# Score, adjacency and feature loads moved from the gpsimd DMA queue to the sync queue, with the attention steps of pass 2 scheduled nine chunks later

A Trainium2 kernel in raw Bass, reviewed for correctness before it was run.

## The reference

~~~python
import numpy as np
import jax
import jax.numpy as jnp
def _softmax(x, axis=-1):
    return jax.nn.softmax(x, axis=axis)
def _gelu(x):
    return jax.nn.gelu(x, approximate=True)
def _silu(x):
    return jax.nn.silu(x)
def _sigmoid(x):
    return jax.nn.sigmoid(x)
def _layernorm(x, axis=-1, eps=1e-05):
    m = jnp.mean(x, axis=axis, keepdims=True)
    v = jnp.var(x, axis=axis, keepdims=True)
    return (x - m) / jnp.sqrt(v + eps)
def _scatter_add(tgt, idx, src, axis=0):
    return tgt.at[idx].add(src)
def _segment_sum(src, seg, n):
    return jax.ops.segment_sum(src, seg, n)
kernel_name = 'mk_adj_preln_d2_adj_r2_15b897'
def setup_inputs(seed: int=0):
    np.random.seed(seed)
    _w = jnp.asarray
    def _rec_inputs():
        import jax
        import jax.numpy as jnp
        _gk = jax.random.key(seed)
        x = -0.001547 + 1.001 * jax.random.normal(jax.random.fold_in(_gk, 1), (64, 128, 128), jnp.float32)
        _a = jax.random.bernoulli(jax.random.fold_in(_gk, 2), 0.125, (64, 128, 128))
        _a = jnp.logical_or(_a, jnp.swapaxes(_a, -1, -2))
        _a = jnp.logical_or(_a, jnp.eye(128, dtype=bool))
        adj = _a.astype(jnp.int32)
        return (x, adj)
    x, adj = _rec_inputs()
    def _L0_gnn_setup():
        import jax, jax.numpy as jnp
        import numpy as np
        EPS = 1e-05
        NEG = jnp.float32(-9000000000000000.0)
        def _leaky(z):
            return jnp.where(z >= 0, z, 0.01 * z)
        key = jax.random.key(seed)
        ks = jax.random.split(key, 12)
        B, N, d_in, d_hid, d_out = (4, 256, 128, 128, 128)
        d_mid = d_in // 2
        s = lambda fan: 1.0 / np.sqrt(fan)
        inp = {'x': jax.random.normal(ks[0], (B, N, d_in), dtype=jnp.float32), 'A_init': jax.random.randint(ks[1], (B, N, N), 0, 2, dtype=jnp.int32), 'W1': jax.random.normal(ks[2], (d_mid, d_in), dtype=jnp.float32) * s(d_in), 'b1': jnp.zeros((d_mid,), dtype=jnp.float32), 'g1': jnp.ones((d_mid,), dtype=jnp.float32), 'be1': jnp.zeros((d_mid,), dtype=jnp.float32), 'W2': jax.random.normal(ks[3], (1, d_mid), dtype=jnp.float32) * s(d_mid), 'b2': jnp.zeros((1,), dtype=jnp.float32), 'Wg': jax.random.normal(ks[4], (d_hid, d_in), dtype=jnp.float32) * s(d_in), 'bg': jnp.zeros((d_hid,), dtype=jnp.float32), 'gg': jnp.ones((d_hid,), dtype=jnp.float32), 'beg': jnp.zeros((d_hid,), dtype=jnp.float32), 'Wt': jax.random.normal(ks[5], (d_out, d_in + d_hid), dtype=jnp.float32) * s(d_in + d_hid), 'bt': jnp.zeros((d_out,), dtype=jnp.float32)}
        return inp
    _L0_gnn_all = _L0_gnn_setup()
    _L0_gnn_in = {k: v for k, v in _L0_gnn_all.items() if k in ('W1', 'b1', 'g1', 'be1', 'W2', 'b2', 'Wg', 'bg', 'gg', 'beg', 'Wt', 'bt')}
    del _L0_gnn_all
    def _L1_gnn_setup():
        import jax, jax.numpy as jnp
        import numpy as np
        B, N, F_IN, F_OUT = (8, 1024, 128, 128)
        ALPHA = 0.2
        NEG_INF = -9000000000000000.0
        key = jax.random.key(seed)
        k1, k2, k3, k4 = jax.random.split(key, 4)
        mag = 0.1
        inputs = jax.random.normal(k1, (B, N, F_IN), dtype=jnp.float32)
        adj = jax.random.randint(k2, (B, N, N), 0, 2, dtype=jnp.int32)
        W = jax.random.uniform(k3, (F_IN, F_OUT), dtype=jnp.float32, minval=-mag, maxval=mag)
        a = jax.random.uniform(k4, (2 * F_OUT, 1), dtype=jnp.float32, minval=-mag, maxval=mag)
        return {'inputs': inputs, 'adj': adj, 'W': W, 'a': a}
    _L1_gnn_all = _L1_gnn_setup()
    _L1_gnn_in = {k: v for k, v in _L1_gnn_all.items() if k in ('W', 'a')}
    del _L1_gnn_all
    return {'x': x, 'adj': adj, 'L0_gnn_W1': _L0_gnn_in['W1'], 'L0_gnn_b1': _L0_gnn_in['b1'], 'L0_gnn_g1': _L0_gnn_in['g1'], 'L0_gnn_be1': _L0_gnn_in['be1'], 'L0_gnn_W2': _L0_gnn_in['W2'], 'L0_gnn_b2': _L0_gnn_in['b2'], 'L0_gnn_Wg': _L0_gnn_in['Wg'], 'L0_gnn_bg': _L0_gnn_in['bg'], 'L0_gnn_gg': _L0_gnn_in['gg'], 'L0_gnn_beg': _L0_gnn_in['beg'], 'L0_gnn_Wt': _L0_gnn_in['Wt'], 'L0_gnn_bt': _L0_gnn_in['bt'], 'L1_gnn_W': _L1_gnn_in['W'], 'L1_gnn_a': _L1_gnn_in['a']}
def reference(x, adj, L0_gnn_W1, L0_gnn_b1, L0_gnn_g1, L0_gnn_be1, L0_gnn_W2, L0_gnn_b2, L0_gnn_Wg, L0_gnn_bg, L0_gnn_gg, L0_gnn_beg, L0_gnn_Wt, L0_gnn_bt, L1_gnn_W, L1_gnn_a):
    import jax
    import jax.numpy as jnp
    def _L0_gnn_ref(x, A_init, W1, b1, g1, be1, W2, b2, Wg, bg, gg, beg, Wt, bt):
        import jax, jax.numpy as jnp
        import numpy as np
        EPS = 1e-05
        NEG = jnp.float32(-9000000000000000.0)
        def _leaky(z):
            return jnp.where(z >= 0, z, 0.01 * z)
        D = jnp.abs(x[:, :, None, :] - x[:, None, :, :])
        h = jnp.einsum('bijc,oc->bijo', D, W1) + b1
        m = jnp.mean(h, axis=(0, 1, 2))
        v = jnp.mean((h - m) ** 2, axis=(0, 1, 2))
        h = (h - m) / jnp.sqrt(v + EPS) * g1 + be1
        h = _leaky(h)
        s = jnp.einsum('bijo,uo->biju', h, W2)[..., 0] + b2[0]
        s = jnp.where(A_init > 0, s, NEG)
        A = jax.nn.softmax(s, axis=-1)
        y = jnp.einsum('bij,bjc->bic', A, x)
        y = y @ Wg.T + bg
        mg = jnp.mean(y, axis=(0, 1))
        vg = jnp.mean((y - mg) ** 2, axis=(0, 1))
        y = (y - mg) / jnp.sqrt(vg + EPS) * gg + beg
        y = _leaky(y)
        out = jnp.concatenate([x, y], axis=2) @ Wt.T + bt
        return out
    def _L1_gnn_ref(inputs, adj, W, a):
        import jax, jax.numpy as jnp
        import numpy as np
        B, N, F_IN, F_OUT = (8, 1024, 128, 128)
        ALPHA = 0.2
        NEG_INF = -9000000000000000.0
        h = jnp.einsum('bnf,fo->bno', inputs, W)
        attn_self = h @ a[:F_OUT]
        attn_neigh = h @ a[F_OUT:]
        dense = attn_self + jnp.swapaxes(attn_neigh, 1, 2)
        dense = jnp.where(dense >= 0, dense, ALPHA * dense)
        attention = jnp.where(adj > 0, dense, NEG_INF)
        attention = jax.nn.softmax(attention, axis=1)
        h_prime = jnp.einsum('bnm,bmo->bno', attention, h)
        return jax.nn.elu(h_prime)
    h = jnp.maximum(_layernorm(x, axis=-1), 0.0)
    x = x + _L0_gnn_ref(h, adj, L0_gnn_W1, L0_gnn_b1, L0_gnn_g1, L0_gnn_be1, L0_gnn_W2, L0_gnn_b2, L0_gnn_Wg, L0_gnn_bg, L0_gnn_gg, L0_gnn_beg, L0_gnn_Wt, L0_gnn_bt)
    h = jnp.maximum(_layernorm(x, axis=-1), 0.0)
    x = x + _L1_gnn_ref(h, adj, L1_gnn_W, L1_gnn_a)
    return x
_drawn_inputs = setup_inputs
def setup_inputs(seed=0):
    import zlib
    import numpy as np
    out = dict(_drawn_inputs(seed))
    spreads = {'L0_gnn_b1': (0.0, 0.8),
     'L0_gnn_g1': (1.0, 0.2),
     'L0_gnn_be1': (0.0, 0.405),
     'L0_gnn_bg': (0.0, 0.8),
     'L0_gnn_gg': (1.0, 0.2),
     'L0_gnn_beg': (0.0, 0.1),
     'L0_gnn_bt': (0.0, 0.1)}
    factors = {}
    for name, (base, spread) in spreads.items():
        noise = np.random.default_rng([zlib.crc32(name.encode()), seed]).standard_normal(out[name].shape)
        drawn = base * np.exp(spread * noise) if base else spread * noise
        out[name] = jnp.asarray(drawn.astype(out[name].dtype))
    for name, factor in factors.items():
        out[name] = (out[name] * factor).astype(out[name].dtype)
    return out
~~~

## The kernel before

This version passed the check below.

Parts that the change does not touch are left out, as marked.

~~~python
from contextlib import ExitStack
import numpy as np
import concourse.bass as bass
from concourse import mybir
F32 = mybir.dt.float32
I32 = mybir.dt.int32
ALU = mybir.AluOpType
ACT = mybir.ActivationFunctionType
AX = mybir.AxisListType
B, N, C = 64, 128, 128
MID = 64
EPS = 1e-5
NEG = -9e15
SLOPE0, SLOPE1 = 0.01, 0.2
QUAD = 4
NQ = B // QUAD
PAIRS = float(B * N * N)
BLK = 8
NBLK = N // BLK
WIDE = 1024
BANK = 512
DIAG = 5
LAST = 8
CHUNKS = [[k, NBLK - 2 - k] for k in range(7)] + [[7]]
CHUNKS.insert(DIAG, None)
NCH = len(CHUNKS)
TILES = [2] * LAST + [1]
FLAT = sum(TILES) * BANK
PER = 2 * NCH
ROUNDS = 5
ROUND_END = [1, 3, 5, 7, 8]
SLOTS = 6
RECT = 2
LAG1 = 1
LAG = 3
KEEP = (0, 1, 3, 4, 6, 7)
KEPT = [k for k in range(PER) if k % NCH in KEEP]
PLAIN = [k for k in range(PER) if k % NCH not in KEEP]
NK, NP = len(KEPT), len(PLAIN)
PLAIN_SLOTS = NP // 2
ZRING = 4
LRING = 6
NR = 2 * ROUNDS
ROUND_ENDS = [e + NCH * c for c in range(2) for e in ROUND_END]
def strip(block):
    return BLK * (block + 1), N - BLK * (block + 1)
def two_layers(nc, x, adj, adj_t, w1, w1_tt, wg_t, wt1_t, wt2_t, l1_w, l1_wt, cols, bt_rows,
               ident_in, fold_in, half_in, out):
    flat = nc.dram_tensor("score_rows", [B, FLAT], F32, kind="Internal").ap()
    kept_dram = nc.dram_tensor("kept_products", [NQ, NK, 128, 2 * BANK], F32, kind="Internal").ap()
# ... lines 51 to 54 left out
    with ExitStack() as ctx:
        def sb(name, shape, dt=F32):
            return ctx.enter_context(nc.sbuf_tensor(name, shape, dt))
        def sem(name):
            return ctx.enter_context(nc.semaphore(name))
# ... lines 60 to 106 left out
        psum = ctx.enter_context(nc.psum_tensor("psum", [128, 8, BANK], F32))
# ... lines 108 to 144 left out
        row_ready = sem("row_ready")
        rows_stored = [sem("rows_stored0"), sem("rows_stored1")]
        s_up_clear = sem("s_up_clear")
        s_in = sem("s_in")
        adj_in = sem("adj_in")
        hq_in = sem("hq_in")
        diag_set = sem("diag_set")
        s_half_ready = sem("s_half_ready")
        mask_ready = sem("mask_ready")
        s_sum = sem("s_sum")
        s_masked = sem("s_masked")
# ... lines 156 to 160 left out
        prob_tr_ready = sem("prob_tr_ready")
        mixed = sem("mixed")
        mix_ready = sem("mix_ready")
        y_mm = sem("y_mm")
# ... lines 165 to 183 left out
        def group(g):
            return h_nat[:, 16 * g:16 * g + 16, :]
        def sq_tile(g):
            return diff[g][:, :, :].rearrange("p a (b c) -> p (a b) c", c=C)
# ... lines 188 to 196 left out
        def rounds_before(i, k):
            back = 0
            if k < 0:
                k += PER
                back = 1
            return (i - back) * NR + next(n for n, e in enumerate(ROUND_ENDS) if k <= e) + 1
        def ended(i, k, lag, depth):
            m = k - lag
            if m >= 0:
                return [(i, ROUND_ENDS.index(m))] if m in ROUND_ENDS else []
            return [(i - 1, ROUND_ENDS.index(m + PER))] if depth > 0 and m + PER in ROUND_ENDS else []
        def att_steps(table, i, k, depth):
            found = []
            if k in table and depth > 0:
                found.append((table[k], i - 1))
            if k + PER in table and depth > 1:
                found.append((table[k + PER], i - 2))
            return found
        def att_rest(table):
            return [(table[p], NQ - 2) for p in sorted(table) if p >= PER] + [(table[p], NQ - 1) for p in sorted(table)]
        @block.sync
        def _(sp):
            for g in range(4):
                sp.dma_start(h_nat[:, 16 * g:16 * g + 16, :], x_n[:, 16 * g:16 * g + 16, :]).then_inc(x_in[g], 16)
            def store_rows(i, c):
                sp.wait_ge(row_ready, (i * 2 + c + 1) * ROUNDS)
                dst = flat[bass.ds(i * QUAD + 2 * c, 2), :]
                for q in range(4):
                    sp.dma_start(dst[:, 0:16 * BANK].rearrange("b (r q x) -> b r q x", q=4, x=BANK)[:, :, q, :],
                                 s_row[c][32 * q:32 * q + 2, 0:4, :]).then_inc(rows_stored[c], 16)
                sp.dma_start(dst[:, 16 * BANK:FLAT], s_row[c][0:2, 4, :]).then_inc(rows_stored[c], 16)
            def store_kept(i):
                for n in range(NK):
                    sp.wait_ge(prod_free, chunk_at(i, KEPT[n]) + 1)
                    sp.dma_start(kept_dram[bass.ds(i, 1), n, :, :].rearrange("a p x -> p (a x)"),
                                 kept[n % ZRING][:, :]).then_inc(kept_stored[n % ZRING], 16)
            store_kept(0)
            with sp.Fori(1, NQ) as i:
                store_kept(i)
            for z in range(ZRING):
                sp.wait_ge(kept_stored[z], NQ * NK // ZRING * 16)
            sp.wait_ge(kept_counted, NQ * NK)
            sp.wait_ge(prod_ready[0], NQ * PER)
            def load_kept(i, n, depth):
                if depth > 0 or n >= LRING:
                    back, m = (0, n - LRING) if n >= LRING else (1, n - LRING + NK)
                    sp.wait_ge(round_done, rounds_before(i - back, KEPT[m]))
                sp.dma_start(loaded[n % LRING][:, :],
                             kept_dram[bass.ds(i, 1), n, :, :].rearrange("a p x -> p (a x)"))\
                  .then_inc(kept_in[n % LRING], 16)
            def graphs(i, depth):
                for n in range(NK):
                    if n == 2 and depth > 0:
                        store_rows(i - 1, 0)
                    if n == 8 and depth > 0:
                        store_rows(i - 1, 1)
                    load_kept(i, n, depth)
            graphs(0, 0)
            graphs(1, 1)
            with sp.Fori(2, NQ) as i:
                graphs(i, 2)
            store_rows(NQ - 1, 0)
            store_rows(NQ - 1, 1)
            final["sync"](sp, x_n, out_n, adj_tn, h_nat, h_tr, y_ready)
        @block.gpsimd
        def _(pool):
            nc.gpsimd.memset(minus_half[:, :], -0.5)
            nc.gpsimd.memset(ones[:, :], 1.0)
            nc.gpsimd.memset(w2_rows[:, :], 0.0)
            nc.gpsimd.memset(keep_rows[:, :], 0.0)
            nc.gpsimd.memset(lin_rows[:, :, :], 0.0).then_inc(consts_set, 1)
            nc.gpsimd.memset(s_up[:, :, :], 0.0).then_inc(s_up_clear, 1)
            pool.wait_ge(consts_set, 1)
            for g in range(4):
                pool.wait_ge(var_ready, g + 1)
                nc.gpsimd.tensor_tensor(ln_rstd(g), ln_var(g), minus_half[:, 0:16], ALU.pow).then_inc(rstd_ready, 1)
            pool.wait_ge(stat_var, 1)
            nc.gpsimd.tensor_tensor(sc(11), sc(10), minus_half[:, 0:1], ALU.pow).then_inc(stat_rstd, 1)
            def load_scores(i, first):
                for c in range(2):
                    pool.wait_ge(rows_stored[c], (i + 1) * 5 * 16)
                if not first:
                    pool.wait_ge(s_half_ready, i)
                else:
                    pool.wait_ge(s_up_clear, 1)
                src = flat[bass.ds(i * QUAD, QUAD), :]
                for k, blocks in enumerate(CHUNKS):
                    at = k * WIDE
                    if blocks is None:
                        pool.dma_start(s_dg[:, :, :], src[:, at:at + WIDE].rearrange("b (p j) -> p b j", j=BLK))\
                          .then_inc(s_in, 16)
                        continue
                    for blk in blocks:
                        j0, n = strip(blk)
                        pool.dma_start(s_up[BLK * blk:BLK * blk + BLK, :, j0:N],
                                     src[:, at:at + BLK * n].rearrange("b (p j) -> p b j", j=n))\
                          .then_inc(s_in, 16)
                        at += BLK * n
            def load_graphs(i, first):
                if not first:
                    pool.wait_ge(mask_ready, i)
                    pool.wait_ge(mixed, i)
                pool.dma_start(adj_sb[:, :, :], adj_n[:, bass.ds(i * QUAD, QUAD), :]).then_inc(adj_in, 16)
                pool.dma_start(h_q[:, :, :], h_nat[:, bass.ds(i * QUAD, QUAD), :]).then_inc(hq_in, 16)
            def assemble(i):
                pool.wait_ge(s_in, (i + 1) * 16 * 16)
                if not isinstance(i, int) or i > 0:
                    pool.wait_ge(s_sum, i)
                nc.gpsimd.tensor_tensor(s_all[:, :, :].rearrange("p b (k j) -> p b k j", j=BLK),
                                        s_dg[:, :, :].unsqueeze(2).broadcast_to([N, QUAD, NBLK, BLK]),
                                        half[:, :, :].unsqueeze(1).broadcast_to([N, QUAD, NBLK, BLK]),
                                        ALU.mult).then_inc(diag_set, 1)
                pool.wait_ge(adj_in, (i + 1) * 16)
                if not isinstance(i, int) or i > 0:
                    pool.wait_ge(s_masked, i)
                pool.wait_ge(diag_set, i + 1)
                nc.gpsimd.tensor_tensor(s_all[:, :, :], s_all[:, :, :], s_up[:, :, :], ALU.add)\
                  .then_inc(s_half_ready, 1)
                nc.gpsimd.tensor_scalar(mneg[:, :, :], adj_sb[:, :, :], 0.0, NEG, ALU.is_le, ALU.mult)\
                  .then_inc(mask_ready, 1)
            pool.wait_ge(weights_in, 16 * 12)
            load_graphs(0, True)
            load_scores(0, True)
            assemble(0)
            with pool.Fori(1, NQ) as i:
                load_graphs(i, False)
                load_scores(i, False)
                assemble(i)
            pool.wait_ge(bn2_var, 1)
            nc.gpsimd.tensor_tensor(bag[:, 3:4], bag[:, 2:3], minus_half[:, 0:1], ALU.pow).then_inc(bn2_rstd, 1)
            final["gpsimd"](pool, bt_sb, minus_half)
        @block.scalar
        def _(act):
            for t, src in ((w1_sb, w1), (w1tt_sb, w1_tt), (wg_sb, wg_t), (wt1_sb, wt1_t), (wt2_sb, wt2_t),
                           (l1w_sb, l1_w), (l1wt_sb, l1_wt), (col, cols), (bt_sb, bt_rows),
                           (ident, ident_in), (fold, fold_in)):
                act.dma_start(t[:, :], src).then_inc(weights_in, 16)
            act.dma_start(half[:, :, :], half_in).then_inc(weights_in, 16)
            for g in range(4):
                act.wait_ge(centred, g + 1)
                nc.scalar.activation(sq_tile(g), group(g), ACT.Square).then_inc(squared, 1)
                if g > 0:
                    act.wait_ge(turned, g)
                    nc.scalar.copy(h_tr[:, 16 * g - 16:16 * g, :], tr_tile(g - 1)).then_inc(h_tr_ready, 1)
            act.wait_ge(turned, 4)
            nc.scalar.copy(h_tr[:, 48:64, :], tr_tile(3)).then_inc(h_tr_ready, 1)
            def absolute(phase, i, k):
                n = WIDE if k % NCH != LAST else BANK
                at, slot = diff_place(phase, i, k)
                act.wait_ge(diff_ready[phase], at + 1)
                tile = diff[slot][:, :, 0:n]
                acc = sum_d[:, bass.ds(i * NP + PLAIN.index(k), 1)] if phase == 0 and k in PLAIN else None
                nc.scalar.activation(tile, tile, ACT.Abs, accum_out=acc).then_inc(abs_ready[phase], 1)
            def take(i, k, depth):
                t = TILES[k % NCH]
                act.wait_ge(prod_ready[0], chunk_at(i, k) + 1)
                tile = prod[k % 3][:, 0:t, :]
                if k in PLAIN:
                    nc.scalar.activation(tile, tile, ACT.Square, bias=sc(0),
                                         accum_out=sum_q[:, bass.ds(i * NP + PLAIN.index(k), 1)]).then_inc(prod_free, 1)
                    return
                n = KEPT.index(k)
# ... lines 359 to 362 left out
            def pass1_body(i, first):
                for k in range(PER):
                    absolute(0, i, k)
                    if k > 0:
                        if first and k - 1 == PLAIN[0]:
                            act.wait_ge(shift_ready, 1)
                        take(i, k - 1, 0 if first else 1)
                    elif not first:
                        take(i - 1, PER - 1, 1)
            pass1_body(0, True)
            with act.Fori(1, NQ) as i:
                pass1_body(i, False)
            take(NQ - 1, PER - 1, 1)
            def rectify(i, k, depth):
                t = TILES[k % NCH]
                if depth > 0 or k >= SLOTS:
                    act.wait_ge(round_done, rounds_before(i, k - SLOTS))
                if k in PLAIN:
                    p = PLAIN.index(k)
                    act.wait_ge(prod_ready[1], i * NP + p + 1)
                    src = prod[p % 2][:, 0:t, :].rearrange("p a b -> p (a b)")
                else:
                    n = KEPT.index(k)
                    act.wait_ge(kept_in[n % LRING], (i * (NK // LRING) + n // LRING + 1) * 16)
                    src = loaded[n % LRING][:, :]
                nc.scalar.activation(relu[k % SLOTS][:, 0:t * BANK], src, ACT.Relu, bias=sc(14), scale=sc(12))\
                  .then_inc(relu_ready, 1)
            def exps(i):
                act.wait_ge(s_shifted, i + 1)
                nc.scalar.activation(prob[:, :, :], s_all2[:, :, :], ACT.Exp).then_inc(exp_done, 1)
            def pass2_body(i, depth):
                for k in range(PER):
                    if k in PLAIN:
                        absolute(1, i, k)
                    if k >= RECT:
                        rectify(i, k - RECT, depth)
                    elif depth > 0:
                        rectify(i - 1, k - RECT + PER, depth - 1)
                    for step, j in att_steps({16: exps}, i, k, depth):
                        step(j)
            act.wait_ge(pass2_ready, 1)
            pass2_body(0, 0)
            pass2_body(1, 1)
            with act.Fori(2, NQ) as i:
                pass2_body(i, 2)
            for k in range(PER - RECT, PER):
                rectify(NQ - 1, k, 2)
            exps(NQ - 1)
            act.wait_ge(bn2_ready, 1)
            final["scalar"](act, bag, h_nat, h_tr)
        @block.tensor
        def _(pe):
            pe.wait_ge(weights_in, 16 * 12)
            nc.tensor.matmul(psum[:, 0, 0:1], l1wt_sb[:, :], A1, start=True, stop=True)
            nc.tensor.matmul(psum[:, 0, 1:2], l1wt_sb[:, :], A2, start=True, stop=True).then_inc(wa_mm, 1)
            pe.wait_ge(wa_ready, 1)
            for g in range(4):
                pe.wait_ge(h_ready, g + 1)
                if g >= 2:
                    pe.wait_ge(h_tr_ready, g - 1)
                for b in range(16):
                    last = nc.tensor.transpose(tr_tile(g)[:, b // 4, 128 * (b % 4):128 * (b % 4) + 128],
                                               h_nat[:, 16 * g + b, :], ident[:, :])
                last.then_inc(turned, 1)
            pe.wait_ge(h_tr_ready, 4)
            def products(phase, i, k):
                at, slot = diff_place(phase, i, k)
                n = k % 3 if phase == 0 else PLAIN.index(k) % 2
                pe.wait_ge(abs_ready[phase], at + 1)
                for t in range(TILES[k % NCH]):
                    for g in range(2):
                        last = nc.tensor.matmul(prod[n][MID * g:MID * g + MID, t, :], w1tt_sb[:, 0:MID],
                                                diff[slot][:, g, t * BANK:t * BANK + BANK],
                                                start=True, stop=True)
                last.then_inc(prod_ready[phase], 1)
            def pass1_body(i, first):
                for k in range(PER):
                    if not (first and k < 3):
                        pe.wait_ge(prod_free, chunk_at(i, k) - 2)
                    products(0, i, k)
                    if first and k == PLAIN[0]:
                        nc.tensor.matmul(score[0][:, 0:1], w1tt_sb[:, :], sum_d[:, 0:1],
                                         start=True, stop=True).then_inc(shift_mm, 1)
            pass1_body(0, True)
            with pe.Fori(1, NQ) as i:
                pass1_body(i, False)
            pe.wait_ge(stat_sums, 1)
            nc.tensor.matmul(score[0][:, 1:2], w1tt_sb[:, :], sc(3), start=True, stop=False)
            nc.tensor.matmul(score[0][:, 1:2], fold[:, :], sc(22), start=False, stop=True)
            nc.tensor.matmul(score[0][:, 2:3], fold[:, :], sc(6), start=True, stop=True).then_inc(stat_mm, 1)
            pe.wait_ge(stat_lin, 1)
            nc.tensor.matmul(score[0][:, 3:4], w1_sb[:, :], st[0:MID, 16:17], start=True, stop=True)
            nc.tensor.matmul(score[0][:, 4:5], ones[:, :], st[0:MID, 17:18], start=True, stop=True).then_inc(stat_lin_mm, 1)
            pe.wait_ge(pass2_ready, 1)
            def parts(done):
                c, r = divmod(done, ROUNDS)
                return [(q, c * NCH + (4 * r + q) // 2, q % 2) for q in range(4 if r < ROUNDS - 1 else 1)]
            def slopes(i, done, depth):
                if depth > 0 or done >= 2:
# ... lines 462 to 464 left out
                for g in range(2):
                    for q, k, t in tiles:
                        if k in PLAIN:
                            slot = diff_place(1, 0, k)[1]
                            last = nc.tensor.matmul(bank[32 * q:32 * q + 32, :], lin_rows[:, g, :],
                                                    diff[slot][:, g, t * BANK:t * BANK + BANK],
                                                    start=(g == 0), stop=False)
                        elif g == 0:
                            n = KEPT.index(k)
                            if t == 0:
                                pe.wait_ge(kept_in[n % LRING], (i * (NK // LRING) + n // LRING + 1) * 16)
                            last = nc.tensor.matmul(bank[32 * q:32 * q + 32, :], keep_rows[:, :],
                                                    loaded[n % LRING][:, t * BANK:t * BANK + BANK],
                                                    start=True, stop=False)
                last.then_inc(lin_done, 1)
            def scores(i, done):
                pe.wait_ge(relu_ready, chunk_at(i, ROUND_ENDS[done]) + 1)
                for q, k, t in parts(done):
                    last = nc.tensor.matmul(score[done % 2][32 * q:32 * q + 32, :], w2_rows[:, :],
                                            relu[k % SLOTS][:, t * BANK:t * BANK + BANK], start=False, stop=True)
                last.then_inc(round_done, 1)
            def att_sum(i):
                pe.wait_ge(s_half_ready, i + 1)
                for b in range(QUAD):
                    nc.tensor.matmul(att[0][:, b, :], ident[:, :], s_all[:, b, :], start=True, stop=False)
                    last = nc.tensor.matmul(att[0][:, b, :], s_all[:, b, :], ident[:, :], start=False, stop=True)
                last.then_inc(s_sum, 1)
            def att_turn(i):
                pe.wait_ge(prob_ready, i + 1)
                for b in range(QUAD):
                    last = nc.tensor.transpose(att[1][:, b, :], prob[:, b, :], ident[:, :])
                last.then_inc(prob_turned, 1)
            def att_mix(i):
                pe.wait_ge(prob_tr_ready, i + 1)
                pe.wait_ge(hq_in, (i + 1) * 16)
                for b in range(QUAD):
                    last = nc.tensor.matmul(att[0][:, b, :], h_q[:, b, :], prob_tr[:, b, :], start=True, stop=True)
                last.then_inc(mixed, 1)
            def att_out(i):
                pe.wait_ge(mix_ready, i + 1)
                nc.tensor.matmul(psum[:, 5, :], wg_sb[:, :], mix[:, :, :].rearrange("p b n -> p (b n)"),
                                 start=True, stop=True).then_inc(y_mm, 1)
            ATT = {13: att_sum, 18: att_turn, 20: att_mix, 22: att_out}
            def pass2_body(i, depth):
                for k in range(PER):
                    if k in PLAIN:
                        p = PLAIN.index(k)
                        if depth > 0 or p >= 2:
                            back, m = (0, p - 2) if p >= 2 else (1, p - 2 + NP)
                            pe.wait_ge(relu_ready, chunk_at(i - back, PLAIN[m]) + 1)
                        products(1, i, k)
                    for j, done in ended(i, k, LAG, depth):
                        scores(j, done)
                    for j, done in ended(i, k, LAG1, depth):
                        slopes(j, done, depth)
                    for step, j in att_steps(ATT, i, k, depth):
                        step(j)
            pass2_body(0, 0)
            pass2_body(1, 1)
            with pe.Fori(2, NQ) as i:
                pass2_body(i, 2)
            for k in range(LAG):
                for j, done in ended(NQ, k, LAG, 2):
                    scores(j, done)
                if k < LAG1:
                    for j, done in ended(NQ, k, LAG1, 2):
                        slopes(j, done, 2)
            for step, j in att_rest(ATT):
                step(j)
            final["tensor"](pe, wt1_sb, wt2_sb, l1w_sb, w1a, w2a, ident)
        @block.vector
        def _(dve):
# ... lines 537 to 541 left out
            def centre(g):
                dve.wait_ge(x_in[g], 16)
                dve.wait_ge(dve_ln, ln_step(nc.vector.tensor_reduce(ln_sum(g), group(g), AX.X, ALU.add)))
                dve.wait_ge(dve_ln, ln_step(nc.vector.tensor_scalar(ln_sum(g), ln_sum(g), 1.0 / C, None, ALU.mult)))
                nc.vector.tensor_tensor(group(g), group(g), bcast(ln_sum(g), C), ALU.subtract).then_inc(centred, 1)
            def scale(g):
# ... lines 548 to 563 left out
            def differences(phase, i, k, depth):
                at, slot = diff_place(phase, i, k)
                if phase == 0 and (depth > 0 or k >= SLOTS):
                    dve.wait_ge(prod_ready[0], at - SLOTS + 1)
                elif phase == 1 and (depth > 0 or k >= NCH):
                    dve.wait_ge(lin_done, rounds_before(i, k - NCH))
                c, m = divmod(k, NCH)
                tile = diff[slot]
                two = h_tr[:, bass.ds(i * QUAD + 2 * c, 2), :]
                if CHUNKS[m] is None:
                    for g in range(2):
                        one = h_tr[:, bass.ds(i * QUAD + 2 * c + g, 1), :].rearrange("p a (k j) -> p (a k) j", j=BLK)
                        last = nc.vector.tensor_tensor(
                            tile[:, g, :].rearrange("p (k i j) -> p k i j", i=BLK, j=BLK),
                            one.unsqueeze(2).broadcast_to([C, NBLK, BLK, BLK]),
                            one.unsqueeze(3).broadcast_to([C, NBLK, BLK, BLK]), ALU.subtract)
                    last.then_inc(diff_ready[phase], 1)
                    return
                at = 0
                for blk in CHUNKS[m]:
                    j0, n = strip(blk)
                    last = nc.vector.tensor_tensor(
                        tile[:, :, at:at + BLK * n].rearrange("p a (i j) -> p a i j", j=n),
                        two[:, :, j0:N].unsqueeze(2).broadcast_to([C, 2, BLK, n]),
                        two[:, :, j0 - BLK:j0].unsqueeze(3).broadcast_to([C, 2, BLK, n]), ALU.subtract)
                    at += BLK * n
                last.then_inc(diff_ready[phase], 1)
            def count_kept(i, k):
# ... lines 592 to 609 left out
            with dve.Fori(1, NQ) as i:
                pass1_body(i, False)
            for k in range(PER - 3, PER):
                if k in KEPT:
# ... lines 614 to 630 left out
            then(nc.vector.bn_aggr(st[:, 20:22], kept_st[:, :, :, :].rearrange("p n t s -> p (n t s)")))
            nc.vector.tensor_scalar(sc(22), sc(20), kept_n, None, ALU.mult)
            then(nc.vector.tensor_tensor(sc(23), sc(20), sc(0), ALU.add))
            then(nc.vector.tensor_tensor(sc(23), sc(23), sc(23), ALU.mult))
            then(nc.vector.tensor_tensor(sc(23), sc(23), sc(21), ALU.add))
            nc.vector.scalar_tensor_tensor(sc(6), sc(23), kept_n, sc(6), ALU.mult, ALU.add).then_inc(stat_sums, 1)
            dve.wait_ge(stat_mm, 1)
            then(nc.vector.tensor_scalar(sc(7), score[0][:, 1:2], 1.0 / PAIRS, None, ALU.mult))
            then(nc.vector.tensor_tensor(sc(8), sc(7), sc(0), ALU.add))
            then(nc.vector.tensor_tensor(sc(9), sc(8), sc(8), ALU.mult))
            then(nc.vector.scalar_tensor_tensor(sc(9), score[0][:, 2:3], 1.0 / PAIRS, sc(9), ALU.mult, ALU.subtract))
            nc.vector.tensor_scalar(sc(10), sc(9), EPS, None, ALU.add).then_inc(stat_var, 1)
            dve.wait_ge(stat_rstd, 1)
            then(nc.vector.tensor_tensor(sc(12), sc(11), G1, ALU.mult))
# ... lines 645 to 647 left out
            then(nc.vector.tensor_tensor(sc(14), sc(14), BE1, ALU.add))
            then(nc.vector.tensor_scalar(sc(15), W2, SLOPE0, None, ALU.mult))
            then(nc.vector.tensor_tensor(sc(16), sc(15), sc(12), ALU.mult))
            nc.vector.tensor_tensor(sc(17), sc(15), sc(14), ALU.mult).then_inc(stat_lin, 1)
            for g in range(2):
                part = slice(MID * g, MID * g + MID)
                nc.vector.tensor_scalar(w2_rows[part, g:g + 1], col[part, 3:4], 1.0 - SLOPE0, None, ALU.mult)
                nc.vector.tensor_copy(keep_rows[part, g:g + 1], st[part, 16:17])
            dve.wait_ge(stat_lin_mm, 1)
# ... lines 657 to 660 left out
            def evacuate(i, done, depth):
                c, r = divmod(done, ROUNDS)
                dve.wait_ge(round_done, i * NR + done + 1)
                if depth > 0:
                    dve.wait_ge(rows_stored[c], i * 80)
                p = 128 if r < ROUNDS - 1 else 32
                nc.vector.tensor_copy(s_row[c][0:p, r, :], score[done % 2][0:p, :]).then_inc(row_ready, 1)
            def link(i, n, ins):
                ins.then_inc(dve_att, 1)
                dve.wait_ge(dve_att, i * 4 + n)
            def att_scores(i):
                dve.wait_ge(s_sum, i + 1)
                dve.wait_ge(mask_ready, i + 1)
                nc.vector.scalar_tensor_tensor(s_all2[:, :, :], att[0], sc(18), mneg[:, :, :], ALU.add, ALU.add)\
                  .then_inc(s_masked, 1)
                dve.wait_ge(s_masked, i + 1)
                link(i, 1, nc.vector.tensor_reduce(rows[:, 0, :], s_all2[:, :, :], AX.X, ALU.max))
                nc.vector.tensor_tensor(s_all2[:, :, :], s_all2[:, :, :], bcast(rows[:, 0, :], N), ALU.subtract)\
                  .then_inc(s_shifted, 1)
            def att_norm(i):
                dve.wait_ge(exp_done, i + 1)
                link(i, 2, nc.vector.tensor_reduce(rows[:, 1, :], prob[:, :, :], AX.X, ALU.add))
                link(i, 3, nc.vector.reciprocal(rows[:, 2, :], rows[:, 1, :]))
                nc.vector.tensor_tensor(prob[:, :, :], prob[:, :, :], bcast(rows[:, 2, :], N), ALU.mult)\
                  .then_inc(prob_ready, 1)
            def att_copy(i):
                dve.wait_ge(prob_turned, i + 1)
                nc.vector.tensor_copy(prob_tr[:, :, :], att[1]).then_inc(prob_tr_ready, 1)
            def att_mix(i):
                dve.wait_ge(mixed, i + 1)
                nc.vector.tensor_copy(mix[:, :, :], att[0]).then_inc(mix_ready, 1)
            def att_y(i):
                dve.wait_ge(y_mm, i + 1)
                y = h_nat[:, bass.ds(i * QUAD, QUAD), :]
                link(i, 4, nc.vector.tensor_scalar(y, att[1], BG, None, ALU.add))
                nc.vector.bn_stats(bst[:, bass.ds(i, 1), :].rearrange("p a s -> p (a s)"),
                                   y.rearrange("p b n -> p (b n)")).then_inc(y_ready, 1)
            ATT = {17: att_scores, 20: att_norm, 22: att_copy, 24: att_mix, 26: att_y}
            AHEAD = 3
            def pass2_body(i, depth):
                for k in range(PER):
                    if k in PLAIN:
                        differences(1, i, k, depth)
                    for j, done in ended(i, k, LAG + AHEAD, depth):
                        evacuate(j, done, depth if k >= LAG + AHEAD else depth - 1)
                    for step, j in att_steps(ATT, i, k, depth):
                        step(j)
            pass2_body(0, 0)
            pass2_body(1, 1)
            with dve.Fori(2, NQ) as i:
                pass2_body(i, 2)
            for k in range(LAG + AHEAD):
                for j, done in ended(NQ, k, LAG + AHEAD, 2):
                    evacuate(j, done, 2)
            for step, j in att_rest(ATT):
                step(j)
            def then2(n, ins):
                ins.then_inc(bn2, 1)
                dve.wait_ge(bn2, n)
            dve.wait_ge(y_ready, NQ)
            then2(1, nc.vector.bn_aggr(bag[:, 0:2], bst[:, :, :].rearrange("p q s -> p (q s)")))
            nc.vector.tensor_scalar(bag[:, 2:3], bag[:, 1:2], EPS, None, ALU.add).then_inc(bn2_var, 1)
            dve.wait_ge(bn2_rstd, 1)
            then2(2, nc.vector.tensor_tensor(bag[:, 4:5], bag[:, 3:4], GG, ALU.mult))
            then2(3, nc.vector.tensor_tensor(bag[:, 5:6], bag[:, 0:1], bag[:, 4:5], ALU.mult))
            nc.vector.tensor_tensor(bag[:, 6:7], BEG, bag[:, 5:6], ALU.subtract).then_inc(bn2_ready, 1)
            final["vector"](dve, h_nat, bn2_ready)
def final_tiles(nc, sb, sem, diff, relu, psum):
    NS = 4
    NI = B // (4 * NS)
# ... lines 731 to 753 left out
    def graphs(i, q):
        return bass.ds((i * NS + q) * 4, 4)
    def flat(t):
        return t.rearrange("p b n -> p (b n)")
    def loop(eng, body):
        body(0, True)
        with eng.Fori(1, NI) as i:
            body(i, False)
    def sync(sp, x_n, out_n, adj_tn, h_nat, h_tr, y_ready):
        sp.wait_ge(y_ready, NQ)
        def loads_a(i, first):
            for q in range(NS):
                if not first:
                    sp.wait_ge(x1_ready, at(i - 1, q))
                    sp.wait_ge(o_mm, at(i - 1, q))
                sp.dma_start(X[q], x_n[:, graphs(i, q), :]).then_inc(x_in2[q], 16)
                sp.dma_start(H[q], h_tr[:, graphs(i, q), :]).then_inc(h_in2[q], 16)
        def stores_a(i):
            for q in range(NS):
                sp.wait_ge(x1_ready, at(i, q))
                sp.dma_start(h_nat[:, graphs(i, q), :], X1[q]).then_inc(x1_kept[q], 16)
        loads_a(0, True)
        with sp.Fori(1, NI) as i:
            loads_a(i, False)
            stores_a(i - 1)
        stores_a(NI - 1)
# ... lines 780 to 782 left out
        def loads_b(i, first):
            for q in range(NS):
                if not first:
                    sp.wait_ge(att_mm, at(i - 1, q))
                    sp.wait_ge(mask_set, at(i - 1, q))
# ... lines 788 to 798 left out
        for q in range(NS):
            sp.wait_ge(out_stored[q], 16 * NI)
    def gpsimd(pool, bt_sb, minus_half):
        def body_a(i, first):
            for q in range(NS):
                pool.wait_ge(x_in2[q], (i + 1) * 16)
                nc.gpsimd.tensor_tensor(X[q], X[q], bt_sb[:, :].unsqueeze(1).broadcast_to([128, 4, 128]),
                                        ALU.add).then_inc(x_bt, 1)
            for q in range(NS):
                pool.wait_ge(var2_ready, at(i, q))
                nc.gpsimd.tensor_tensor(small[:, q, 3, :], small[:, q, 2, :], minus_half[:, 0:4], ALU.pow)\
                  .then_inc(rstd2_ready, 1)
        loop(pool, body_a)
    def scalar(act, bag, h_nat, h_tr):
        def body_a(i, first):
            for q in range(NS):
# ... lines 815 to 891 left out
    def vector(dve, h_nat, bn2_ready):
        LINKS_A, LINKS_B = 3, 5
# ... lines 894 to 962 left out
def kernel(**inputs):
# ... lines 964 to 986 left out
    aps = [nc.dram_tensor(k, v.shape, mybir.dt.from_np(v.dtype), kind="ExternalInput").ap() for k, v in arrays.items()]
    out = nc.dram_tensor("out", (B, N, C), F32, kind="ExternalOutput").ap()
# ... lines 989 to 992 left out
~~~

## The change

The per-quad loads (score strips, adjacency, node features) leave the gpsimd queue, so that Pool only runs `assemble` and the transfers use hardware descriptor generation from SP. SP spreads the strip loads between the `load_kept` transfers, two chunks per slot, once the rows of the previous quad are stored. Because scores now arrive later, the attention steps on the tensor, vector and scalar engines all move back by nine chunks. The scalar tail gains one more `exps` call to match.

~~~diff
--- before.py
+++ after.py
@@ -224,8 +224,37 @@
                 for q in range(4):
                     sp.dma_start(dst[:, 0:16 * BANK].rearrange("b (r q x) -> b r q x", q=4, x=BANK)[:, :, q, :],
                                  s_row[c][32 * q:32 * q + 2, 0:4, :]).then_inc(rows_stored[c], 16)
                 sp.dma_start(dst[:, 16 * BANK:FLAT], s_row[c][0:2, 4, :]).then_inc(rows_stored[c], 16)
+            def load_scores(i, chunks, first):
+                if 0 in chunks:
+                    for c in range(2):
+                        sp.wait_ge(rows_stored[c], (i + 1) * 5 * 16)
+                    if not first:
+                        sp.wait_ge(s_half_ready, i)
+                    else:
+                        sp.wait_ge(s_up_clear, 1)
+                src = flat[bass.ds(i * QUAD, QUAD), :]
+                for k in chunks:
+                    at = k * WIDE
+                    if CHUNKS[k] is None:
+                        sp.dma_start(s_dg[:, :, :], src[:, at:at + WIDE].rearrange("b (p j) -> p b j", j=BLK))\
+                          .then_inc(s_in, 16)
+                        continue
+                    for blk in CHUNKS[k]:
+                        j0, n = strip(blk)
+                        sp.dma_start(s_up[BLK * blk:BLK * blk + BLK, :, j0:N],
+                                     src[:, at:at + BLK * n].rearrange("b (p j) -> p b j", j=n))\
+                          .then_inc(s_in, 16)
+                        at += BLK * n
+            def load_adj(i, first):
+                if not first:
+                    sp.wait_ge(mask_ready, i)
+                sp.dma_start(adj_sb[:, :, :], adj_n[:, bass.ds(i * QUAD, QUAD), :]).then_inc(adj_in, 16)
+            def load_h(i, first):
+                if not first:
+                    sp.wait_ge(mixed, i)
+                sp.dma_start(h_q[:, :, :], h_nat[:, bass.ds(i * QUAD, QUAD), :]).then_inc(hq_in, 16)
             def store_kept(i):
                 for n in range(NK):
                     sp.wait_ge(prod_free, chunk_at(i, KEPT[n]) + 1)
                     sp.dma_start(kept_dram[bass.ds(i, 1), n, :, :].rearrange("a p x -> p (a x)"),
@@ -247,17 +276,25 @@
             def graphs(i, depth):
                 for n in range(NK):
                     if n == 2 and depth > 0:
                         store_rows(i - 1, 0)
-                    if n == 8 and depth > 0:
+                    if n == 6 and depth > 0:
                         store_rows(i - 1, 1)
+                        load_adj(i - 1, depth == 1)
+                    if n > 6 and depth > 0:
+                        load_scores(i - 1, range(2 * (n - 7), min(2 * (n - 6), NCH)), depth == 1)
                     load_kept(i, n, depth)
+                if depth > 0:
+                    load_h(i - 1, depth == 1)
             graphs(0, 0)
             graphs(1, 1)
             with sp.Fori(2, NQ) as i:
                 graphs(i, 2)
             store_rows(NQ - 1, 0)
             store_rows(NQ - 1, 1)
+            load_adj(NQ - 1, False)
+            load_scores(NQ - 1, range(NCH), False)
+            load_h(NQ - 1, False)
             final["sync"](sp, x_n, out_n, adj_tn, h_nat, h_tr, y_ready)
         @block.gpsimd
         def _(pool):
             nc.gpsimd.memset(minus_half[:, :], -0.5)
@@ -271,34 +308,8 @@
                 pool.wait_ge(var_ready, g + 1)
                 nc.gpsimd.tensor_tensor(ln_rstd(g), ln_var(g), minus_half[:, 0:16], ALU.pow).then_inc(rstd_ready, 1)
             pool.wait_ge(stat_var, 1)
             nc.gpsimd.tensor_tensor(sc(11), sc(10), minus_half[:, 0:1], ALU.pow).then_inc(stat_rstd, 1)
-            def load_scores(i, first):
-                for c in range(2):
-                    pool.wait_ge(rows_stored[c], (i + 1) * 5 * 16)
-                if not first:
-                    pool.wait_ge(s_half_ready, i)
-                else:
-                    pool.wait_ge(s_up_clear, 1)
-                src = flat[bass.ds(i * QUAD, QUAD), :]
-                for k, blocks in enumerate(CHUNKS):
-                    at = k * WIDE
-                    if blocks is None:
-                        pool.dma_start(s_dg[:, :, :], src[:, at:at + WIDE].rearrange("b (p j) -> p b j", j=BLK))\
-                          .then_inc(s_in, 16)
-                        continue
-                    for blk in blocks:
-                        j0, n = strip(blk)
-                        pool.dma_start(s_up[BLK * blk:BLK * blk + BLK, :, j0:N],
-                                     src[:, at:at + BLK * n].rearrange("b (p j) -> p b j", j=n))\
-                          .then_inc(s_in, 16)
-                        at += BLK * n
-            def load_graphs(i, first):
-                if not first:
-                    pool.wait_ge(mask_ready, i)
-                    pool.wait_ge(mixed, i)
-                pool.dma_start(adj_sb[:, :, :], adj_n[:, bass.ds(i * QUAD, QUAD), :]).then_inc(adj_in, 16)
-                pool.dma_start(h_q[:, :, :], h_nat[:, bass.ds(i * QUAD, QUAD), :]).then_inc(hq_in, 16)
             def assemble(i):
                 pool.wait_ge(s_in, (i + 1) * 16 * 16)
                 if not isinstance(i, int) or i > 0:
                     pool.wait_ge(s_sum, i)
@@ -314,14 +325,10 @@
                   .then_inc(s_half_ready, 1)
                 nc.gpsimd.tensor_scalar(mneg[:, :, :], adj_sb[:, :, :], 0.0, NEG, ALU.is_le, ALU.mult)\
                   .then_inc(mask_ready, 1)
             pool.wait_ge(weights_in, 16 * 12)
-            load_graphs(0, True)
-            load_scores(0, True)
             assemble(0)
             with pool.Fori(1, NQ) as i:
-                load_graphs(i, False)
-                load_scores(i, False)
                 assemble(i)
             pool.wait_ge(bn2_var, 1)
             nc.gpsimd.tensor_tensor(bag[:, 3:4], bag[:, 2:3], minus_half[:, 0:1], ALU.pow).then_inc(bn2_rstd, 1)
             final["gpsimd"](pool, bt_sb, minus_half)
@@ -397,17 +404,18 @@
                     if k >= RECT:
                         rectify(i, k - RECT, depth)
                     elif depth > 0:
                         rectify(i - 1, k - RECT + PER, depth - 1)
-                    for step, j in att_steps({16: exps}, i, k, depth):
+                    for step, j in att_steps({25: exps}, i, k, depth):
                         step(j)
             act.wait_ge(pass2_ready, 1)
             pass2_body(0, 0)
             pass2_body(1, 1)
             with act.Fori(2, NQ) as i:
                 pass2_body(i, 2)
             for k in range(PER - RECT, PER):
                 rectify(NQ - 1, k, 2)
+            exps(NQ - 2)
             exps(NQ - 1)
             act.wait_ge(bn2_ready, 1)
             final["scalar"](act, bag, h_nat, h_tr)
         @block.tensor
@@ -503,9 +511,9 @@
             def att_out(i):
                 pe.wait_ge(mix_ready, i + 1)
                 nc.tensor.matmul(psum[:, 5, :], wg_sb[:, :], mix[:, :, :].rearrange("p b n -> p (b n)"),
                                  start=True, stop=True).then_inc(y_mm, 1)
-            ATT = {13: att_sum, 18: att_turn, 20: att_mix, 22: att_out}
+            ATT = {22: att_sum, 27: att_turn, 29: att_mix, 31: att_out}
             def pass2_body(i, depth):
                 for k in range(PER):
                     if k in PLAIN:
                         p = PLAIN.index(k)
@@ -694,9 +702,9 @@
                 y = h_nat[:, bass.ds(i * QUAD, QUAD), :]
                 link(i, 4, nc.vector.tensor_scalar(y, att[1], BG, None, ALU.add))
                 nc.vector.bn_stats(bst[:, bass.ds(i, 1), :].rearrange("p a s -> p (a s)"),
                                    y.rearrange("p b n -> p (b n)")).then_inc(y_ready, 1)
-            ATT = {17: att_scores, 20: att_norm, 22: att_copy, 24: att_mix, 26: att_y}
+            ATT = {26: att_scores, 29: att_norm, 31: att_copy, 33: att_mix, 35: att_y}
             AHEAD = 3
             def pass2_body(i, depth):
                 for k in range(PER):
                     if k in PLAIN:
~~~

## The check

The check is the build for the chip, then a run in the instruction-level simulator with its race detector on. The run must end, and the outputs must be finite and agree with the reference within bounds. The ways it can end:

A. it passes
B. a data race: two accesses to the same memory (SBUF, PSUM or DRAM) that nothing orders, a PSUM bank conflict among them
C. a semaphore race: a wait that different increments can meet, or an increment or clear that is not ordered with a wait and can change what the wait sees
D. deadlock or hang: instructions wait on each other for ever, whether the build finds the cycle, the simulator stops, or the run times out
E. NaN or inf turns up in an output or on the way
F. wrong values: finite, but they differ from the reference by more than the check allows
G. a read of memory that was never written or still holds another tile's data, or an access out of bounds
H. the build refuses the kernel: no space, an operand or instruction that the hardware rules do not allow, or a check of the builder such as low-precision accumulation
I. the chip stops the program with an error

## The review, before the run

**SP order and deadlock (highest risk).** SP is in order and now carries waits on Pool and PE.
- In `graphs(i)`, n=6 waits in `store_rows(i-1, 1)` for `row_ready` 10·i. The last of those increments is `evacuate(i-1, 9)` at DVE k=5 of body i. It needs `scores(i-1, 9)` at PE k=2, and neither needs a kept load with n≥6.
- `load_adj(i-1)` waits `mask_ready` ≥ i-1, which is `assemble(i-2)`. Its strips were issued in `graphs(i-1)`. Its `s_sum` and `s_masked` waits are met by `att_sum(i-3)` and `att_scores(i-3)` in body i-1.
- `load_h(i-1)` waits `mixed` ≥ i-1, reached by `att_mix(i-2)` at PE k=11 of body i. Everything PE needs up to there is already issued: kept n≤7, and `load_h(i-2)` from the end of `graphs(i-1)`. The next SP item, `load_kept(i+1, 0)`, waits for a round done at PE k=13 anyway.

No cycle appears.

**Attention schedule.** Keys 22/27/29/31 become PE k=4/9/11/13 with j=i-2. Keys 26/29/31/33/35 become DVE k=8/11/13/15/17. Key 25 becomes ACT k=7. The largest key is 35, still below 2·PER=36, so `att_steps` reaches every one.

The shift equals NCH=9. `PLAIN` and `ROUND_ENDS` repeat every 9, so the relative order against products, slopes, scores and evacuations is unchanged. One example is PE `att_mix` at k=11, which waits for DVE `att_copy` at k=13. That needs `evacuate(i, 3)`, hence `scores(i, 3)` at PE k=10, which is earlier. ACT at k=7 waits for DVE k=8, which needs only PE k=4.

**Tails.** Bodies 2..15 handle j=0..13. `att_rest` emits 14 and 15 on PE and DVE because all keys are ≥ PER. ACT now has `exps(NQ - 2)` and `exps(NQ - 1)`. SP's tail issues the quad-15 loads; `load_h(NQ - 1, False)` waits for `att_mix(14)` in the PE tail, whose features were loaded at the end of `graphs(15)`.

**Counts.** n=7..11 give chunk ranges 0-1, 2-3, 4-5, 6-7 and 8. That is 15 strips plus the diagonal, 16 DMAs × 16 = 256 per quad, matching `pool.wait_ge(s_in, (i + 1) * 16 * 16)`. `rows_stored` is 5×16=80 per quad and half, and no later store is issued before SP's own wait. `adj_in` and `hq_in` have one transfer outstanding at a time.

**Buffers.**
- `s_up` and `s_dg`: rewritten after `s_half_ready` ≥ i. The add that raises it follows the `diag_set` wait, so the `s_dg` read is covered too. The first load waits `s_up_clear`.
- `adj_sb` is guarded by `mask_ready`, and `h_q` by `mixed`.
- `h_nat`: `att_y` overwrites quad j only after `y_mm`, which follows `mixed`, which follows `hq_in`. The in-place write cannot pass the read.
- DRAM `flat`: SP waits both `rows_stored` semaphores before chunk 0, and later chunks follow in program order. This wait is required, since the Trainium skill's page "DMA: Bandwidth & Descriptors" says sharing a queue does not order a read after a write.
- `att[0]` and `att[1]`: `att_out(j)` still precedes `att_sum(j+1)`, and `att_turn(j+1)` waits `prob_ready`, raised after `att_y(j)` has read the bank.
- `prob`, `s_all2`, `mix` and the `dve_att` count keep the same per-quad sequence.
- First loads come after SP's end-of-pass-1 waits and a pass-2 `row_ready`, so any reuse of pass-1 storage is ordered.

**Build rules.** The same skill page makes casting DMAs SWDGE only, so the `adj_sb` load must not cast. Its declaration is not shown; `I32` is defined, and `final["sync"]` is handed `adj_tn`, which suggests no cast. SP already issues DMAs with run-time offsets on DRAM and SBUF. Descriptor counts are small, with 512 runs for the diagonal.

**Least trust:** the SP loop, where a wait on Pool or PE could hold back a kept load that they need. The numbers above clear it.

Chances: A 0.88, B 0.03, C 0.02, D 0.03, E 0.005, F 0.01, G 0.005, H 0.015, I 0.005.

Forecast: A

## The result

The version passed the check.

## An earlier try

An earlier version of this change deadlocked:

~~~text
DeadlockException: Deadlock detected!
simulate(): machine quiescent with 23 timeline(s) still parked — deadlock:
  core 0 I-1535: parked on SemWait { wait: SyncWait { sync_type: semaphore, id: 128, ant_name: Some("kept_in0"), wait_mode: sem_ge_reg, wait_value: None, wait_reg: Some("Activation_tmp_1532") }, receive_overhead_ns: 8 }
  core 0 I-1537: parked on DeviceAcquire { device: Engine { engine: Activation, component: WAIT_STAGE }, role: OTHER, parts: DeviceParts { mask: 65535, mode: 0 } }
  core 0 I-2605: parked on DeviceAcquire { device: Engine { engine: PE, component: WAIT_STAGE }, role: OTHER, parts: DeviceParts { mask: 65535, mode: 0 } }
  core 0 I-2605: parked on SemWait { wait: SyncWait { sync_type: semaphore, id: 128, ant_name: Some("kept_in0"), wait_mode: sem_ge_reg, wait_value: None, wait_reg: Some("PE_tmp_2602") }, receive_overhead_ns: 29 }
  core 0 I-2606: parked on DeviceAcquire { device: Engine { engine: PE, component: WAIT_STAGE }, role: OTHER, parts: DeviceParts { mask: 65535, mode: 0 } }
  core 0 I-2608: parked on DeviceAcquire { device: Engine { engine: PE, component: WAIT_STAGE }, role: OTHER, parts: DeviceParts { mask: 65535, mode: 0 } }
[cut]
~~~

From that version to this one:

~~~diff
--- before.py
+++ after.py
@@ -240,23 +240,25 @@
                         sp.dma_start(s_dg[:, :, :], src[:, at:at + WIDE].rearrange("b (p j) -> p b j", j=BLK))\
                           .then_inc(s_in, 16)
                         continue
                     for blk in CHUNKS[k]:
                         j0, n = strip(blk)
                         sp.dma_start(s_up[BLK * blk:BLK * blk + BLK, :, j0:N],
                                      src[:, at:at + BLK * n].rearrange("b (p j) -> p b j", j=n))\
                           .then_inc(s_in, 16)
                         at += BLK * n
-            def load_graphs(i, first):
+            def load_adj(i, first):
                 if not first:
                     sp.wait_ge(mask_ready, i)
+                sp.dma_start(adj_sb[:, :, :], adj_n[:, bass.ds(i * QUAD, QUAD), :]).then_inc(adj_in, 16)
+            def load_h(i, first):
+                if not first:
                     sp.wait_ge(mixed, i)
-                sp.dma_start(adj_sb[:, :, :], adj_n[:, bass.ds(i * QUAD, QUAD), :]).then_inc(adj_in, 16)
                 sp.dma_start(h_q[:, :, :], h_nat[:, bass.ds(i * QUAD, QUAD), :]).then_inc(hq_in, 16)
             def store_kept(i):
                 for n in range(NK):
                     sp.wait_ge(prod_free, chunk_at(i, KEPT[n]) + 1)
                     sp.dma_start(kept_dram[bass.ds(i, 1), n, :, :].rearrange("a p x -> p (a x)"),
                                  kept[n % ZRING][:, :]).then_inc(kept_stored[n % ZRING], 16)
             store_kept(0)
             with sp.Fori(1, NQ) as i:
                 store_kept(i)
@@ -271,30 +273,33 @@
                 sp.dma_start(loaded[n % LRING][:, :],
                              kept_dram[bass.ds(i, 1), n, :, :].rearrange("a p x -> p (a x)"))\
                   .then_inc(kept_in[n % LRING], 16)
             def graphs(i, depth):
                 for n in range(NK):
                     if n == 2 and depth > 0:
                         store_rows(i - 1, 0)
                     if n == 6 and depth > 0:
                         store_rows(i - 1, 1)
-                        load_graphs(i - 1, depth == 1)
+                        load_adj(i - 1, depth == 1)
                     if n > 6 and depth > 0:
                         load_scores(i - 1, range(2 * (n - 7), min(2 * (n - 6), NCH)), depth == 1)
                     load_kept(i, n, depth)
+                if depth > 0:
+                    load_h(i - 1, depth == 1)
             graphs(0, 0)
             graphs(1, 1)
             with sp.Fori(2, NQ) as i:
                 graphs(i, 2)
             store_rows(NQ - 1, 0)
             store_rows(NQ - 1, 1)
-            load_graphs(NQ - 1, False)
+            load_adj(NQ - 1, False)
             load_scores(NQ - 1, range(NCH), False)
+            load_h(NQ - 1, False)
             final["sync"](sp, x_n, out_n, adj_tn, h_nat, h_tr, y_ready)
         @block.gpsimd
         def _(pool):
             nc.gpsimd.memset(minus_half[:, :], -0.5)
             nc.gpsimd.memset(ones[:, :], 1.0)
             nc.gpsimd.memset(w2_rows[:, :], 0.0)
             nc.gpsimd.memset(keep_rows[:, :], 0.0)
             nc.gpsimd.memset(lin_rows[:, :, :], 0.0).then_inc(consts_set, 1)
             nc.gpsimd.memset(s_up[:, :, :], 0.0).then_inc(s_up_clear, 1)
~~~

## Which parts matter

Each of these was run through the same check:

- the change without its part at lines 251 to 260 (from `if n == 8 and depth > 0:`) of the kernel before: deadlocked ("DeadlockException: Deadlock detected! / simulate(): machine quiescent with 40 timeline(s) still parked — deadlock: /   core 0 I-1370: parked on SemWait { wait: SyncWait { sync_type: semaphore, id: 121, ant_name: Some("prod_ready2"), wait_mode: sem_ge_reg, wait_value: None, wait_reg: Some("Activation_tmp_1354") }, receive_overhead_ns: 8 }")
- the change without its part at lines 275 to 300 (from `def load_scores(i, first):`) of the kernel before: passed the check

## Why

The riskiest place is SP. It runs in order and now holds waits on Pool and PE between the `load_kept` transfers that PE and ACT need.

**The earlier try decides this point.** There, `load_graphs(i - 1, depth == 1)` stood at n=6, before `load_kept(i, 6)`, and carried `sp.wait_ge(mixed, i)`.
- The first trip on which that wait is issued is `graphs(2, 2)`, since `graphs(1, 1)` passes `first` as true. It asks for `mixed` ≥ 1, raised by `att_mix(0)`.
- In PE order, `att_mix` has key 29, so `att_mix(0)` is in body 2 at k=11. In that same step `slopes` for round 5 comes first. Its parts are chunks 9 and 10, which are kept loads n=6 and n=7. It waits on `kept_in[n % LRING]`, slot 0 for n=6.
- So PE waits for a load that SP has not issued, and SP waits for a PE step behind that wait. ACT stops too, at `rectify(2, 9)` in its k=11.

The log shows PE and Activation parked on `kept_in0`. No line for SP is among those printed, and the trip is counted here, not printed.

**Why the final order holds.** `load_h` now stands after the n loop.
- The waits inside kept loads 6 to 11 are for rounds 0 to 3 of quad i. PE finishes those by `scores(i, 3)` at k=10. The strip loads between them wait, at n=7, for stores already issued and for `s_half_ready` ≥ i-1, which `assemble(i-2)` raises.
- When `load_h` waits for `att_mix(i-2)` at k=11, loads 6 and 7 are already issued.
- `load_adj` stays at n=6. Its `mask_ready` ≥ i-1 comes from `assemble(i-2)`, whose strips were issued in `graphs(i-1)`. Its `s_sum` and `s_masked` waits are met by PE k=4 and DVE k=8 of body i-1.
- `store_rows(i - 1, 1)` needs DVE k=5 and PE k=2 of body i, both ahead of chunk 9.

**The runs with a part left out.**
- Without lines 251 to 260 the SP loop and tail never call the loads, while Pool's calls are gone as well. No engine then raises `s_in`, `assemble(0)` never passes, and PE stops at `att_sum(0)` in body 2, k=4. ACT's next need is `products(1, 2, 5)`, which fits the printed `prod_ready2`; that this names `prod_ready[1]` is read from the fit, as the declaration is left out. This shows that the calls are needed, not that their exact places are.
- Without lines 275 to 300 only Pool's uncalled `def`s remain, and the run passes. Their removal changes nothing.

**Counts and reuse.** Fifteen strips and the diagonal give 16 × 16 = 256 on `s_in`, as `pool.wait_ge(s_in, (i + 1) * 16 * 16)` asks. The next quad's strips wait for `s_half_ready`, which Pool raises after that wait and after reading `s_dg` and `s_up`. Before reading `flat`, SP waits for all five stores of both halves. `h_q` is rewritten only after `mixed`; `adj_sb` only after `mask_ready`.

**Tails.** With key 25, the ACT bodies reach quad 13, so `exps(NQ - 2)` is needed. Leaving it out would park ACT on `s_shifted` for quad 15 while DVE waits on `exp_done` for quad 14; by count, not run. In SP's tail `load_scores(NQ - 1, ...)` precedes `load_h`, so Pool is not held by `mixed`.

**Not settled.** Whether the shift of nine chunks is needed for ending, or only for speed, was not run. Nor was the effect of `store_rows` at n=6 instead of n=8 on its own.

## On a chip

The pass does not show whether the move gains time on a chip. On trn2 the Trainium skill's page "DMA: Bandwidth & Descriptors" says SP-issued copies on fewer than 16 engines raise part of their increment at once; the eight-partition strips fall under that, but the code waits only for the full 256, with the next quad's strips held back until then. No chip run is shown.

## The review in hindsight

The forecast was right. The deciding step was the `load_h` bullet: "Everything PE needs up to there is already issued: kept n≤7". It set the PE step that raises `mixed` (k=11) against the kept loads that PE needs before it. That is the very pair on which the earlier try stopped: there the same wait stood before `load_kept(i, 6)`, and `slopes` for chunks 9 and 10 precedes `att_mix` in PE's k=11.

The review also named the SP loop as the place of least trust, and it counted the tail `exps` and the 256 on `s_in` correctly. One thin spot is the `s_half_ready` wait at n=7. The deadlock part does not name it. It is covered all the same, because the `s_half_ready` count it needs comes from the same `assemble(i-2)` as the `mask_ready` count that SP has already waited for at n=6.

## What to carry to other kernels

When loads move onto an in-order DMA queue that also feeds the consumers, place each new wait in code order. Find the instruction that raises the semaphore, list what its engine must pass first, follow the waits met there to the other engines in the same way, and check that every load needed on the way is issued before the wait. Two waits that sit together harmlessly on one queue may need different places on another; here, with this schedule, `mixed` had to move behind kept loads 6 and 7 while `mask_ready` could stay. When step keys in a rolled schedule cross the period, recount which trips the loop covers and which the tail must add.
